# Query projection kept in PSUM with its bias seeded by a one-row matmul, a third early score tile on VectorE, and a new PSUM bank plan for the attention phase

A Trainium2 kernel in raw Bass, reviewed for correctness before it was run.

## The reference

~~~python
import numpy as np
import jax
import jax.numpy as jnp
def _softmax(x, axis=-1):
    return jax.nn.softmax(x, axis=axis)
def _gelu(x):
    return jax.nn.gelu(x, approximate=True)
def _silu(x):
    return jax.nn.silu(x)
def _sigmoid(x):
    return jax.nn.sigmoid(x)
def _layernorm(x, axis=-1, eps=1e-05):
    m = jnp.mean(x, axis=axis, keepdims=True)
    v = jnp.var(x, axis=axis, keepdims=True)
    return (x - m) / jnp.sqrt(v + eps)
def _scatter_add(tgt, idx, src, axis=0):
    return tgt.at[idx].add(src)
def _segment_sum(src, seg, n):
    return jax.ops.segment_sum(src, seg, n)
kernel_name = 'mk_audio_tower_d1_tok_audfeat512_r4_9cf363'
def setup_inputs(seed: int=0):
    np.random.seed(seed)
    _w = jnp.asarray
    def _rec_inputs():
        import jax
        import jax.numpy as jnp
        _rk = jax.random.key(seed)
        x = -0.000292821 + 1.00034 * jax.random.normal(jax.random.fold_in(_rk, 1), (64, 750, 2), jnp.float32)
        return x
    x = _rec_inputs()
    def _L0_tok_setup():
        import jax, jax.numpy as jnp
        import numpy as np
        PATCH_LENGTH = 128
        PATCH_STRIDE = 64
        MODEL_DIM = 128
        LN_EPS = 0.001
        key = jax.random.key(seed)
        k1, k2 = jax.random.split(key)
        B, T, C = (64, 8192, 2)
        x = jax.random.normal(k1, (B, T, C), dtype=jnp.float32)
        in_dim = PATCH_LENGTH * C
        W = jax.random.normal(k2, (in_dim, MODEL_DIM), dtype=jnp.float32) / np.sqrt(in_dim)
        b = jnp.zeros((MODEL_DIM,), dtype=jnp.float32)
        gamma = jnp.ones((MODEL_DIM,), dtype=jnp.float32)
        beta = jnp.zeros((MODEL_DIM,), dtype=jnp.float32)
        return {'x': x, 'W': W, 'b': b, 'gamma': gamma, 'beta': beta}
    _L0_tok_all = _L0_tok_setup()
    _L0_tok_in = {k: v for k, v in _L0_tok_all.items() if k in ('W', 'b', 'gamma', 'beta')}
    del _L0_tok_all
    def _L0_attn_setup():
        import jax, jax.numpy as jnp
        import numpy as np
        B, S, E, H = (2, 1024, 128, 8)
        D = E // H
        key = jax.random.key(seed)
        ks = jax.random.split(key, 6)
        x = jax.random.normal(ks[0], (B, S, E), dtype=jnp.float32)
        scale = E ** (-0.5)
        in_proj_w = jax.random.normal(ks[1], (3 * E, E), dtype=jnp.float32) * scale
        in_proj_b = jnp.zeros((3 * E,), dtype=jnp.float32)
        out_proj_w = jax.random.normal(ks[2], (E, E), dtype=jnp.float32) * scale
        out_proj_b = jnp.zeros((E,), dtype=jnp.float32)
        t = jax.random.normal(ks[3], (H,), dtype=jnp.float32)
        return {'x': x, 'in_proj_w': in_proj_w, 'in_proj_b': in_proj_b, 'out_proj_w': out_proj_w, 'out_proj_b': out_proj_b, 't': t}
    _L0_attn_all = _L0_attn_setup()
    _L0_attn_in = {k: v for k, v in _L0_attn_all.items() if k in ('in_proj_w', 'in_proj_b', 'out_proj_w', 'out_proj_b', 't')}
    del _L0_attn_all
    def _L0_ffn_setup():
        import jax, jax.numpy as jnp
        import numpy as np
        B, S, H, E, F, TOP_K = (4, 512, 128, 16, 256, 2)
        def _moe_forward(inputs, router_w, gate_w, up_w, down_w):
            b, s, h = inputs.shape
            x = inputs.reshape(-1, h)
            T = x.shape[0]
            router_logits = x @ router_w.T
            top_vals, top_idx = jax.lax.top_k(router_logits, TOP_K)
            weights = jax.nn.softmax(top_vals.astype(jnp.float32), axis=-1)
            combine = jnp.zeros((T, router_w.shape[0]), jnp.float32)
            combine = combine.at[jnp.arange(T)[:, None], top_idx].set(weights)
            def step(acc, ew):
                wg, wu, wd, ce = ew
                hid = jax.nn.silu(x @ wg) * (x @ wu)
                y = hid @ wd
                return (acc + ce[:, None] * y, None)
            out0 = jnp.zeros_like(x)
            out, _ = jax.lax.scan(step, out0, (gate_w, up_w, down_w, combine.T))
            return (out.reshape(b, s, h), router_logits, top_idx)
        key = jax.random.key(seed)
        k0, k1, k2, k3, k4 = jax.random.split(key, 5)
        scale = 0.02
        return {'inputs': jax.random.normal(k0, (B, S, H), dtype=jnp.float32), 'router_w': jax.random.normal(k1, (E, H), dtype=jnp.float32) * scale, 'gate_w': jax.random.normal(k2, (E, H, F), dtype=jnp.float32) * scale, 'up_w': jax.random.normal(k3, (E, H, F), dtype=jnp.float32) * scale, 'down_w': jax.random.normal(k4, (E, F, H), dtype=jnp.float32) * scale}
    _L0_ffn_all = _L0_ffn_setup()
    _L0_ffn_in = {k: v for k, v in _L0_ffn_all.items() if k in ('router_w', 'gate_w', 'up_w', 'down_w')}
    del _L0_ffn_all
    return {'x': x, 'L0_tok_W': _L0_tok_in['W'], 'L0_tok_b': _L0_tok_in['b'], 'L0_tok_gamma': _L0_tok_in['gamma'], 'L0_tok_beta': _L0_tok_in['beta'], 'L0_attn_in_proj_w': _L0_attn_in['in_proj_w'], 'L0_attn_in_proj_b': _L0_attn_in['in_proj_b'], 'L0_attn_out_proj_w': _L0_attn_in['out_proj_w'], 'L0_attn_out_proj_b': _L0_attn_in['out_proj_b'], 'L0_attn_t': _L0_attn_in['t'], 'L0_ffn_router_w': _L0_ffn_in['router_w'], 'L0_ffn_gate_w': _L0_ffn_in['gate_w'], 'L0_ffn_up_w': _L0_ffn_in['up_w'], 'L0_ffn_down_w': _L0_ffn_in['down_w']}
def reference(x, L0_tok_W, L0_tok_b, L0_tok_gamma, L0_tok_beta, L0_attn_in_proj_w, L0_attn_in_proj_b, L0_attn_out_proj_w, L0_attn_out_proj_b, L0_attn_t, L0_ffn_router_w, L0_ffn_gate_w, L0_ffn_up_w, L0_ffn_down_w):
    import jax
    import jax.numpy as jnp
    def _L0_tok_ref(x, W, b, gamma, beta):
        import jax, jax.numpy as jnp
        import numpy as np
        PATCH_LENGTH = 128
        PATCH_STRIDE = 64
        MODEL_DIM = 128
        LN_EPS = 0.001
        B, T, C = x.shape
        num_patches = (T - PATCH_LENGTH) // PATCH_STRIDE + 1
        idx = jnp.arange(num_patches)[:, None] * PATCH_STRIDE + jnp.arange(PATCH_LENGTH)[None, :]
        patches = x[:, idx, :]
        patches = patches.reshape(B, num_patches, PATCH_LENGTH * C)
        proj = jnp.einsum('bpf,fd->bpd', patches, W) + b
        mean = jnp.mean(proj, axis=-1, keepdims=True)
        var = jnp.mean(jnp.square(proj - mean), axis=-1, keepdims=True)
        out = (proj - mean) * jax.lax.rsqrt(var + LN_EPS) * gamma + beta
        return out
    def _L0_attn_ref(x, in_proj_w, in_proj_b, out_proj_w, out_proj_b, t):
        import jax, jax.numpy as jnp
        import numpy as np
        B, S, E, H = (2, 1024, 128, 8)
        D = E // H
        b, s, e = x.shape
        h, d = (H, D)
        qkv = x @ in_proj_w.T + in_proj_b
        q, k, v = jnp.split(qkv, 3, axis=-1)
        q = q.reshape(b, s, h, d).transpose(0, 2, 1, 3)
        k = k.reshape(b, s, h, d).transpose(0, 2, 1, 3)
        v = v.reshape(b, s, h, d).transpose(0, 2, 1, 3)
        scores = jnp.einsum('bhqd,bhkd->bhqk', q, k) / jnp.sqrt(jnp.float32(d))
        idx = jnp.arange(s)
        dist2 = (idx[None, :] - idx[:, None]).astype(jnp.float32) ** 2
        sigma = t ** 2
        bias = -dist2[None, :, :] / (2.0 * (sigma ** 2)[:, None, None])
        attn = jax.nn.softmax(scores + bias[None], axis=-1)
        out = jnp.einsum('bhqk,bhkd->bhqd', attn, v)
        out = out.transpose(0, 2, 1, 3).reshape(b, s, e)
        return out @ out_proj_w.T + out_proj_b
    def _L0_ffn_ref(inputs, router_w, gate_w, up_w, down_w):
        import jax, jax.numpy as jnp
        import numpy as np
        B, S, H, E, F, TOP_K = (4, 512, 128, 16, 256, 2)
        def _moe_forward(inputs, router_w, gate_w, up_w, down_w):
            b, s, h = inputs.shape
            x = inputs.reshape(-1, h)
            T = x.shape[0]
            router_logits = x @ router_w.T
            top_vals, top_idx = jax.lax.top_k(router_logits, TOP_K)
            weights = jax.nn.softmax(top_vals.astype(jnp.float32), axis=-1)
            combine = jnp.zeros((T, router_w.shape[0]), jnp.float32)
            combine = combine.at[jnp.arange(T)[:, None], top_idx].set(weights)
            def step(acc, ew):
                wg, wu, wd, ce = ew
                hid = jax.nn.silu(x @ wg) * (x @ wu)
                y = hid @ wd
                return (acc + ce[:, None] * y, None)
            out0 = jnp.zeros_like(x)
            out, _ = jax.lax.scan(step, out0, (gate_w, up_w, down_w, combine.T))
            return (out.reshape(b, s, h), router_logits, top_idx)
        out, router_logits, selected_experts = _moe_forward(inputs, router_w, gate_w, up_w, down_w)
        return out
    h = _L0_tok_ref(x, L0_tok_W, L0_tok_b, L0_tok_gamma, L0_tok_beta)
    h = h + _L0_attn_ref(_layernorm(h, axis=-1), L0_attn_in_proj_w, L0_attn_in_proj_b, L0_attn_out_proj_w, L0_attn_out_proj_b, L0_attn_t)
    h = h + _L0_ffn_ref(_layernorm(h, axis=-1), L0_ffn_router_w, L0_ffn_gate_w, L0_ffn_up_w, L0_ffn_down_w)
    return h
_drawn_inputs = setup_inputs
def setup_inputs(seed=0):
    import zlib
    import numpy as np
    out = dict(_drawn_inputs(seed))
    spreads = {'L0_tok_b': (0.0, 0.1),
     'L0_tok_gamma': (1.0, 0.2),
     'L0_tok_beta': (0.0, 0.1),
     'L0_attn_in_proj_b': (0.0, 0.1),
     'L0_attn_out_proj_b': (0.0, 0.1)}
    factors = {'L0_ffn_router_w': 8.0, 'L0_ffn_gate_w': 8.0, 'L0_ffn_up_w': 8.0, 'L0_ffn_down_w': 8.0}
    for name, (base, spread) in spreads.items():
        noise = np.random.default_rng([zlib.crc32(name.encode()), seed]).standard_normal(out[name].shape)
        drawn = base * np.exp(spread * noise) if base else spread * noise
        out[name] = jnp.asarray(drawn.astype(out[name].dtype))
    for name, factor in factors.items():
        out[name] = (out[name] * factor).astype(out[name].dtype)
    return out
~~~

## The kernel before

This version passed the check below.

Parts that the change does not touch are left out, as marked.

~~~python
from contextlib import ExitStack
import numpy as np
import concourse.bass as bass
from concourse import mybir
F32 = mybir.dt.float32
U32 = mybir.dt.uint32
I32 = mybir.dt.int32
ALU = mybir.AluOpType
ACT = mybir.ActivationFunctionType
AX_X = mybir.AxisListType.X
P = 128
B = 64
S = 10
T = S // 2
D = 128
H = 8
DH = D // H
E = 16
F = 256
TOPK = 2
TOK = B * S
CHUNKS = S + 1
WROW = 2 * F + F
MAXB = TOK // P
NOV = (TOK * TOPK - E) // P
BLK = E + 1
ROWS = E * TOK
ROW = D + 2
NBUF = 4
FILL = 10
EPS_TOK = 1e-3
EPS_LN = 1e-5
FAR = -1e30
C_ID = 0
C_TRI = C_ID + P
C_ONE = C_TRI + P
C_HEAD = C_ONE + P
C_IOTA = C_HEAD + (2 * S - 1) * H
C_EBASE = C_IOTA + E
C_PAR = C_EBASE + E
C_DIST = C_PAR + P
C_HALF = C_DIST + T * S
C_THR = C_HALF + T
C_BLK = C_THR + MAXB - 1
C_DST = C_BLK + NOV
C_WQKV = C_DST + TOPK * T
C_WOUT = C_WQKV + 3 * D
C_WROUTE = C_WOUT + D
C_BQKV = C_WROUTE + E
C_END = C_BQKV + 3
def constants():
    p = np.arange(P)
    c = np.zeros((P, C_WQKV), np.float32)
    c[:, C_ID:C_ID + P] = np.eye(P)
    c[:, C_TRI:C_TRI + P] = p[:, None] < p[None, :]
    c[:, C_ONE:C_ONE + P] = 1.0
    c[:, C_HEAD + (S - 1) * H:C_HEAD + S * H] = (p[:, None] // DH == np.arange(H)[None, :]) * DH ** -0.5
    c[:, C_IOTA:C_IOTA + E] = np.arange(E)
    c[0, C_EBASE:C_EBASE + E] = np.arange(E) * TOK
    c[0:2, C_PAR:C_PAR + P] = np.arange(2)[:, None] == p[None, :] // B
    q = 2 * np.arange(T)[None, :, None] + np.arange(2)[:, None, None]
    c[0:2, C_DIST:C_DIST + T * S] = (-(q - np.arange(S)[None, None, :]) ** 2.0).reshape(2, T * S)
    c[:, C_HALF:C_HALF + T] = -0.5
    c[:, C_THR:C_THR + MAXB - 1] = P * np.arange(1, MAXB)
    c[:, C_BLK:C_BLK + NOV] = np.arange(NOV)
    dst = P * (TOPK * np.arange(T)[None, :] + np.arange(TOPK)[:, None])
    c[:, C_DST:C_WQKV] = dst.reshape(1, -1) + p[:, None]
    return c
def audio_tower(nc, first, rows_d, gb, t_head, table, expert_w, out):
    with ExitStack() as ctx:
        def sb(name, shape, dt=F32):
            return ctx.enter_context(nc.sbuf_tensor(name, shape, dt))
        def sem(name):
            return ctx.enter_context(nc.semaphore(name))
        ps = ctx.enter_context(nc.psum_tensor("ps", [P, 8, 512], F32))
        xw = sb("xw", [P, CHUNKS * B + 2 * D])
        xT = xw[:, 0:CHUNKS * B]
        tokW = xw[:, CHUNKS * B:].rearrange("p (c d) -> p c d", c=2)
        tokB = sb("tokB", [P, D])
        ones = sb("ones", [P, P])
        zeros = sb("zeros", [P, P])
        gbo = sb("gbo", [P, 3, D])
        headT = sb("headT", [2, H])
        cst = sb("cst", [P, C_END])
        expW = sb("expW", [P, E * WROW])
        stats = sb("stats", [P, T, 6])
        mv = sb("mv", [P, T, 2])
        mve = sb("mve", [P, T])
        rstd = sb("rstd", [P, T])
        nmr = sb("nmr", [P, T])
        pg = sb("pg", [P, T, D])
        h = sb("h", [P, T, D])
        hb = sb("hb", [P, T, D])
        xn = sb("xn", [P, T, D])
        xnT = sb("xnT", [P, S, 2, B])
        qT = sb("qT", [P, TOK])
        kT = sb("kT", [P, TOK])
        actw = sb("actw", [1, 1])
        sig = sb("sig", [2, 4, H])
        bias = sb("bias", [2, T, S * H])
        prod = sb("prod", [P, T, S * P])
        sT = sb("sT", [S * H, T, P])
        mx = sb("mx", [P, 2, H])
        sc = sb("sc", [P, 2, S * H])
        ex = sb("ex", [P, 2, S * H])
        den = sb("den", [P, 2, H])
        rden = sb("rden", [P, 2, H])
        pn = sb("pn", [P, 2, S * H])
        v = sb("v", [P, S * D])
        prodv = sb("prodv", [P, 2, S * D])
        osum = sb("osum", [P, 2, D])
# ... lines 112 to 143 left out
        hid = sb("hid", [P, 2, F])
        hidT = sb("hidT", [P, 2, 2, P])
        ys = sb("ys", [P, NBUF, D])
        yi = sb("yi", [P, NBUF], U32)
        yb = sb("yb", [P, TOPK, T, D])
        acc = sb("acc", [P, T, D])
        fin = sb("fin", [P, T, D])
        disp = nc.dram_tensor("disp", [ROWS, ROW], F32).ap()
        ybuf = nc.dram_tensor("ybuf", [TOPK * TOK, D], F32).ap()
        in_first = sem("in_first")
        in_rows = sem("in_rows")
        in_ln = sem("in_ln")
        in_head = sem("in_head")
        in_table = sem("in_table")
        in_expert = sem("in_expert")
        tokB_clear = sem("tokB_clear")
        zeros_set = sem("zeros_set")
        ones_set = sem("ones_set")
        s_blank = sem("s_blank")
        s_filled = sem("s_filled")
        dv = sem("dv")
        var_ready = sem("var_ready")
        rstd_ready = sem("rstd_ready")
        proj_ps = sem("proj_ps")
        h_ready = sem("h_ready")
        hb_ready = sem("hb_ready")
        xn_ready = sem("xn_ready")
        xnT_ps = sem("xnT_ps")
        xnT_even = sem("xnT_even")
        xnT_odd = sem("xnT_odd")
        qk_ps = sem("qk_ps")
        k_ready = sem("k_ready")
        q_ready = sem("q_ready")
        v_ps = sem("v_ps")
        v_ready = sem("v_ready")
# ... lines 179 to 215 left out
        hid_ready = sem("hid_ready")
        hidT_ps = sem("hidT_ps")
        hidT_ready = sem("hidT_ready")
        y_ps = sem("y_ps")
        y_ready = sem("y_ready")
        y_taken = sem("y_taken")
        y_out = [sem(f"y_out{u}") for u in range(NBUF)]
        y_over = sem("y_over")
        over_done = sem("over_done")
        yb_in = [sem(f"yb_in{n}") for n in range(2)]
        fin_ready = sem("fin_ready")
        s_out = sem("s_out")
        ident = cst[:, C_ID:C_ID + P]
        outW = cst[:, C_WOUT:C_WOUT + D]
        routeW = cst[:, C_WROUTE:C_WROUTE + E]
        SCORES = (0, 4, 5, 6, 7)
        HEADS, ROUTE = 1, 2
        VALUES = 5
        IDLE = 7
        FREED = 3
        SENT = (0, 1, 2, 4, 8, TOPK * T)
        EARLY = 2
        GATE, ROWS_T, HID_T, RESULT = (0, 1, 3, 4), 5, 6, (7, 2)
        FIRST_ROWS = (5, 6, 7)
        HALVES = ((0, 3), (3, T))
        def products(engine, i, a=0, b=S):
            return engine.tensor_tensor(
                prod[:, i, a * P:b * P].rearrange("p (k r b) -> p k r b", k=b - a, r=2),
                qT[:, i * P:(i + 1) * P].rearrange("p (r b) -> p r b", r=2).unsqueeze(1)
                .broadcast_to([P, b - a, 2, B]),
                kT[:, a * B:b * B].rearrange("p (k b) -> p k b", k=b - a).unsqueeze(2)
                .broadcast_to([P, b - a, 2, B]), ALU.mult)
        def filled(t):
            return cst[:, C_EBASE:C_EBASE + E] if t == 0 else cum[:, t - 1, :]
        def weighted_values(engine, i):
            return engine.tensor_tensor(
                prodv[:, i % 2, :].rearrange("p (n d) -> p n d", d=DH),
                v[:, :].rearrange("p (n d) -> p n d", d=DH),
                pn[:, i % 2, :].unsqueeze(2).broadcast_to([P, S * H, DH]), ALU.mult)
        def twice(t):
            return (xnT[:, 2 * t:2 * t + 2, :, :],
                    ps[:, t, P:2 * P].rearrange("p (r b) -> p r b", r=2).unsqueeze(2).broadcast_to([P, 2, 2, B]))
        def stream_ps(t):
            return ps[:, SCORES[t], 3 * P:3 * P + D]
        block = ctx.enter_context(nc.Block())
        @block.sync
        def _(sp):
# ... lines 263 to 266 left out
            sp.dma_start(disp.rearrange("(p n r) c -> p n (r c)", p=P, r=FILL),
                         blank[:, :, :].rearrange("p r c -> p (r c)").unsqueeze(1)
                         .broadcast_to([P, ROWS // P // FILL, FILL * ROW])).then_inc(s_filled, 16)
            for g in range(0, E, NBUF):
                sp.dma_start(expW[:, g * WROW:(g + NBUF) * WROW],
                             expert_w[:, g * WROW:(g + NBUF) * WROW]).then_inc(in_expert, 16)
            sp.wait_ge(s_disp, 16 * T * TOPK)
            for u in range(NBUF):
                sp.dma_start(xs[:, u, :], disp[u * TOK:u * TOK + P, :]).then_inc(xs_in[u], 16)
            with sp.Fori(1, E // NBUF) as g:
                for u in range(NBUF):
                    row = sp.snap((g * NBUF + u) * TOK)
                    sp.wait_ge(xs_used, g * NBUF + (u - NBUF + 1))
                    sp.dma_start(xs[:, u, :], disp[bass.ds(row, P), :]).then_inc(xs_in[u], 16)
# ... lines 281 to 303 left out
        def _(pool):
            nc.gpsimd.memset(blank[:, :, :], 0.0).then_inc(s_blank, 1)
            pool.wait_ge(s_blank, 1)
            nc.gpsimd.memset(blank[:, :, D:D + 1], float(4 * TOPK * TOK)).then_inc(s_blank, 1)
            pool.wait_ge(in_table, 16)
            def power(n, a, b):
# ... lines 310 to 315 left out
            pool.wait_ge(h_ready, 2)
            nc.gpsimd.tensor_tensor(hb[:, :, :], h[:, :, :], gbo[:, 2, :].unsqueeze(1).broadcast_to([P, T, D]),
                                    ALU.add).then_inc(hb_ready, 1)
            pool.wait_ge(k_ready, 1)
            pool.wait_ge(q_ready, 1)
            for i in range(EARLY, T):
                products(nc.gpsimd, i).then_inc(prod_ready, 1)
            def weigh(i):
# ... lines 324 to 326 left out
            def dispatch(t, j):
# ... lines 328 to 331 left out
                nc.gpsimd.indirect_dma_start(
                    out=disp, out_offset=bass.IndirectOffsetOnAxis(ap=slot[:, t, j:j + 1], axis=0),
                    in_=pay[:, j, t, :], in_offset=None).then_inc(s_disp, 16)
            def scale_and_shift(t):
                pool.wait_ge(stats_ready, t + 1)
                nc.gpsimd.tensor_scalar(mve[:, t:t + 1], mv[:, t, 1:2], EPS_LN, None, ALU.add).then_inc(pl, 1)
                pool.wait_ge(pl, 3 * t + 1)
                nc.gpsimd.tensor_tensor(rstd[:, t:t + 1], mve[:, t:t + 1], cst[:, C_HALF + t:C_HALF + t + 1],
                                        ALU.pow).then_inc(pl, 1)
                pool.wait_ge(pl, 3 * t + 2)
# ... lines 342 to 355 left out
            def scatter(u, done):
                nc.gpsimd.indirect_dma_start(
                    out=ybuf, out_offset=bass.IndirectOffsetOnAxis(ap=yi[:, u:u + 1], axis=0),
                    in_=ys[:, u, :], in_offset=None, bounds_check=TOPK * TOK - 1,
                    oob_is_err=False).then_inc(done, 16)
            with pool.Fori(0, E // NBUF) as g:
                for u in range(NBUF):
                    pool.wait_ge(y_ready, g * NBUF + (u + 1))
                    pool.sem_inc(y_taken, 1)
                    scatter(u, y_out[u])
            pool.wait_ge(y_ready, BLK)
            scatter(0, y_out[0])
            n_over = pool.value_load(ctl[0:1, 0:1], min_val=0, max_val=NOV)
            with pool.If(n_over > 1):
                with pool.Fori(1, NOV) as i:
                    with pool.If(i < n_over):
                        pool.wait_ge(y_ready, i + BLK)
                        pool.sem_inc(y_taken, 1)
                        scatter(1, y_over)
        @block.scalar
        def _(act):
            act.wait_ge(tokB_clear, 1)
            act.dma_start(tokB[0:1, :], rows_d).then_inc(in_rows, 16)
            act.dma_start(gbo[:, :, :].rearrange("p a d -> p (a d)"), gb.partition_broadcast(P)).then_inc(in_ln, 16)
            act.dma_start(cst[:, :], table).then_inc(in_table, 16)
            act.wait_ge(ones_set, 1)
            nc.scalar.activation(actw[:, :], ones[0:1, 0:1], ACT.Exp)
            act.wait_ge(in_table, 16)
            for t in range(0, T, 2):
                act.wait_ge(xnT_ps, t + 1)
                nc.scalar.copy(*twice(t)).then_inc(xnT_even, 1)
            act.wait_ge(qk_ps, 1)
            nc.scalar.activation(kT[:, :], ps[:, 0:2, :].rearrange("p a b -> p (a b)")[:, 0:TOK],
                                 ACT.Identity, bias=cst[:, C_BQKV + 1:C_BQKV + 2]).then_inc(k_ready, 1)
            act.wait_ge(v_ps, 1)
            nc.scalar.copy(v[:, :], ps[:, VALUES:VALUES + 3, :].rearrange("p a b -> p (a b)")[:, 0:S * D]
                           ).then_inc(v_ready, 1)
            def exponent(i):
                act.wait_ge(sub_ready, i + 1)
                nc.scalar.activation(ex[:, i % 2, :], sc[:, i % 2, :], ACT.Exp).then_inc(exp_ready, 1)
            def take_scores(i):
                act.wait_ge(sT_ps, i + 1)
                nc.scalar.copy(sT[:, i, :], ps[0:S * H, SCORES[i], P:2 * P]).then_inc(sT_ready, 1)
            def normalised(t, n):
                act.wait_ge(nmr_ready, t + 1)
                nc.scalar.activation(pay[:, n, t, 0:D], stream_ps(t), ACT.Identity,
                                     bias=nmr[:, t:t + 1], scale=rstd[:, t:t + 1]).then_inc(x2_ready, 1)
            for i in range(2):
                take_scores(i)
                exponent(i)
            take_scores(2)
            for j in range(T + 1):
                t = j - 1
                if j >= 1:
                    normalised(t, 0)
                    nc.scalar.copy(h2[:, t, :], stream_ps(t)).then_inc(h2_ready, 1)
                if j == 2:
                    exponent(4)
                if j < T:
                    act.wait_ge(o_ps, j + 1)
                    nc.scalar.activation(oT[:, j, :], ps[:, HEADS, 0:P], ACT.Identity,
                                         bias=cst[:, C_BQKV + 2:C_BQKV + 3]).then_inc(oT_ready, 1)
                if j == 1:
                    exponent(3)
                if j >= 1:
                    act.wait_ge(x2T_ps, t + 1)
                    nc.scalar.copy(x2T[:, t, :], ps[:, ROUTE, 0:P]).then_inc(x2T_ready, 1)
                    normalised(t, 1)
                if j == 0:
                    exponent(2)
                if j + 3 < T:
                    take_scores(j + 3)
                if j >= 1:
                    act.wait_ge(top_ready, t + 1)
                    nc.scalar.activation(ed[:, t:t + 1], top[:, t, 0:1], ACT.Exp, bias=top[:, t, 1:2],
                                         scale=-1.0).then_inc(ed_ready, 1)
            nc.scalar.activation(actw[:, :], ones[0:1, 0:1], ACT.Silu)
            def take_rows(b, src, e, bank=ROWS_T):
                act.wait_ge(xsT_ps, e + 1)
                nc.scalar.copy(xsT[:, b, :], ps[:, bank, 0:P]).then_inc(xsT_ready, 1)
                nc.scalar.copy(meta[:, bass.ds(e, 1), :].rearrange("p a c -> p (a c)"),
                               xs[:, src, D:ROW]).then_inc(xs_used, 1)
            def silu(b, e):
                act.wait_ge(g_ps, e + 1)
                nc.scalar.activation(sg[:, b, :], ps[:, GATE[b], 0:F], ACT.Silu).then_inc(sg_ready, 1)
            AHEAD = 3
            for e in range(AHEAD):
                take_rows(e, e, e, FIRST_ROWS[e])
            with act.Fori(0, E // NBUF - 1) as g:
                for u in range(NBUF):
                    silu(u, g * NBUF + u)
                    take_rows((u + AHEAD) % NBUF, (u + AHEAD) % NBUF, g * NBUF + (u + AHEAD))
            for e in range(E - NBUF, BLK):
                silu(e % NBUF, e)
                if e + AHEAD < BLK:
                    take_rows((e + AHEAD) % NBUF, (e + AHEAD) % NBUF, e + AHEAD)
            n_over = act.value_load(ctl[0:1, 0:1], min_val=0, max_val=NOV)
            with act.If(n_over > 1):
                with act.Fori(1, NOV) as i:
                    with act.If(i < n_over):
                        take_rows(0, 0, i + E)
                        silu(0, i + E)
            act.wait_ge(fin_ready, 1)
            act.dma_start(out.rearrange("b (t r) d -> r b t d", r=2)[1], fin[B:P, :, :]).then_inc(s_out, 16)
        @block.vector
        def _(dve):
            count = [0]
            def mark(ins):
                count[0] += 1
                ins.then_inc(dv, 1)
                return count[0]
            def need(step):
                dve.wait_ge(dv, step)
            nc.vector.memset(tokB[:, :], 0.0).then_inc(tokB_clear, 1)
            nc.vector.memset(zeros[:, :], 0.0).then_inc(zeros_set, 1)
            nc.vector.memset(ones[:, :], 1.0).then_inc(ones_set, 1)
            nc.vector.memset(ctl[:, :], 0).then_inc(hid_ready, 1)
            dve.wait_ge(in_ln, 16)
            def centre(n, a, b):
                for t in range(a, b):
                    dve.wait_ge(proj_ps, t + 1)
                    got = mark(nc.vector.bn_stats(stats[:, t, :], ps[:, t, 0:D]))
                    if t > a:
                        need(aggregated)
                        mark(nc.vector.scalar_tensor_tensor(pg[:, t - 1, :], ps[:, t - 1, 0:D], mv[:, t - 1, 0:1],
                                                            gbo[:, 0, :], ALU.subtract, ALU.mult))
                    need(got)
                    aggregated = mark(nc.vector.bn_aggr(mv[:, t, :], stats[:, t, :]))
                need(aggregated)
                nc.vector.tensor_scalar(mve[:, a:b], mv[:, a:b, 1], EPS_TOK, None, ALU.add).then_inc(var_ready, 1)
                return mark(nc.vector.scalar_tensor_tensor(pg[:, b - 1, :], ps[:, b - 1, 0:D], mv[:, b - 1, 0:1],
                                                           gbo[:, 0, :], ALU.subtract, ALU.mult))
            def scale(n, a, b, centred):
                dve.wait_ge(rstd_ready, n)
                need(centred)
                for t in range(a, b):
                    got = mark(nc.vector.scalar_tensor_tensor(h[:, t, :], pg[:, t, :], rstd[:, t:t + 1],
                                                              gbo[:, 1, :], ALU.mult, ALU.add))
                need(got)
                nc.vector.sem_inc(h_ready, 1)
# ... lines 496 to 500 left out
                need(got)
                nc.vector.tensor_scalar(mve[:, a:b], mv[:, a:b, 1], EPS_LN, None, ALU.add).then_inc(var_ready, 1)
            def normal(n, a, b):
                dve.wait_ge(rstd_ready, n)
# ... lines 505 to 516 left out
                nc.vector.tensor_copy(*twice(t)).then_inc(xnT_odd, 1)
            dve.wait_ge(in_head, 16)
            need(mark(nc.vector.tensor_tensor(sig[:, 0, :], headT[:, :], headT[:, :], ALU.mult)))
            need(mark(nc.vector.scalar_tensor_tensor(sig[:, 1, :], sig[:, 0, :], 2.0, sig[:, 0, :],
                                                     ALU.mult, ALU.mult)))
            need(mark(nc.vector.tensor_scalar(sig[:, 2, :], sig[:, 1, :], 1e-37, None, ALU.max)))
            need(mark(nc.vector.reciprocal(sig[:, 3, :], sig[:, 2, :])))
            dve.wait_ge(in_table, 16)
            need(mark(nc.vector.tensor_tensor(
                bias[:, :, :].rearrange("r t (k h) -> r (t k) h", h=H),
                cst[0:2, C_DIST:C_DIST + T * S].unsqueeze(2).broadcast_to([2, T * S, H]),
                sig[:, 3, :].unsqueeze(1).broadcast_to([2, T * S, H]), ALU.mult)))
            nc.vector.tensor_scalar(bias[:, :, :], bias[:, :, :], FAR, None, ALU.max).then_inc(bias_ready, 1)
            nc.vector.tensor_copy(pay[:, :, :, D], cst[:, C_DST:C_WQKV].rearrange("p (j t) -> p j t", j=TOPK))
            dve.wait_ge(qk_ps, 2)
            nc.vector.tensor_scalar(qT[:, :], ps[:, 2:4, :].rearrange("p a b -> p (a b)")[:, 0:TOK],
                                    cst[:, C_BQKV:C_BQKV + 1], None, ALU.add).then_inc(q_ready, 1)
            dve.wait_ge(k_ready, 1)
            dve.wait_ge(q_ready, 1)
            for i in range(EARLY):
                for a in range(0, S, S // 2):
                    products(nc.vector, i, a, a + S // 2).then_inc(prod_first, 1)
            def minus_max(i):
                b = i % 2
                dve.wait_ge(scores_ps, i + 1)
                s = ps[:, SCORES[i], 0:S * H].rearrange("p (k h) -> p k h", h=H)
                need(mark(nc.vector.tensor_reduce(mx[:, b, :], s.rearrange("p k h -> p h k"), AX_X, ALU.max)))
                nc.vector.tensor_tensor(
                    sc[:, b, :].rearrange("p (k h) -> p k h", h=H), s,
                    mx[:, b, :].unsqueeze(1).broadcast_to([P, S, H]), ALU.subtract).then_inc(sub_ready, 1)
            def stream_stats(t):
                dve.wait_ge(a_ps, t + 1)
                need(mark(nc.vector.bn_stats(stats[:, t, :], stream_ps(t))))
                nc.vector.bn_aggr(mv[:, t, :], stats[:, t, :]).then_inc(stats_ready, 1)
            def softmax_and_slots(i, t):
                soft, place = i < T, t >= 0
                if place:
                    dve.wait_ge(ed_ready, t + 1)
                    one = mark(nc.vector.tensor_scalar(ed1[:, t:t + 1], ed[:, t:t + 1], 1.0, None, ALU.add))
                if soft:
                    b = i % 2
                    dve.wait_ge(exp_ready, i + 1)
                    total = mark(nc.vector.tensor_reduce(den[:, b, :], ex[:, b, :].rearrange("p (k h) -> p h k", h=H),
                                                         AX_X, ALU.add))
                if place:
                    need(one)
                    best = mark(nc.vector.reciprocal(pay[:, 0, t, D + 1:ROW], ed1[:, t:t + 1]))
                    dve.wait_ge(rank_ps, t + 1)
                    picked = mark(nc.vector.tensor_tensor(
                        spick[:, t, :, :], oh[:, t, :, :],
                        ps[:, SCORES[t], 2 * P:2 * P + E].unsqueeze(1).broadcast_to([P, TOPK, E]), ALU.mult))
                if soft:
                    need(total)
                    inverse = mark(nc.vector.reciprocal(rden[:, b, :], den[:, b, :]))
                if place:
# ... lines 572 to 574 left out
                    need(picked)
                    row = mark(nc.vector.tensor_reduce(slotf[:, t, :], spick[:, t, :, :], AX_X, ALU.add))
                if soft:
                    need(inverse)
                    nc.vector.tensor_tensor(
                        pn[:, b, :].rearrange("p (k h) -> p k h", h=H),
                        ex[:, b, :].rearrange("p (k h) -> p k h", h=H),
                        rden[:, b, :].unsqueeze(1).broadcast_to([P, S, H]), ALU.mult).then_inc(pn_ready, 1)
                if place:
                    mark(nc.vector.tensor_tensor(cum[:, t, :], filled(t), mask[:, t, :], ALU.add))
                    need(row)
                    nc.vector.tensor_copy(slot[:, t, :], slotf[:, t, :]).then_inc(slot_ready, 1)
# ... lines 587 to 590 left out
            def sum_keys(i):
                nc.vector.tensor_reduce(osum[:, i % 2, :], prodv[:, i % 2, :].rearrange("p (k c) -> p c k", k=S),
                                        AX_X, ALU.add).then_inc(osum_ready, 1)
            def route(i):
                dve.wait_ge(lg_ps, i + 1)
# ... lines 596 to 600 left out
                need(mark(nc.vector.tensor_tensor(
                    oh[:, i, :, :], cst[:, C_IOTA:C_IOTA + E].unsqueeze(1).broadcast_to([P, TOPK, E]),
                    idxf[:, i, :].unsqueeze(2).broadcast_to([P, TOPK, E]), ALU.is_equal)))
                nc.vector.tensor_tensor(mask[:, i, :], oh[:, i, 0, :], oh[:, i, 1, :], ALU.add).then_inc(mask_ready, 1)
            minus_max(0)
            softmax_and_slots(0, -1)
# ... lines 607 to 651 left out
            need(mark(nc.vector.tensor_tensor(eor2[:, :], eor[:, :], eob[:, :], ALU.subtract)))
            need(mark(nc.vector.tensor_scalar(eor[:, :], eor2[:, :], 1.0, float(ROWS // P - 1), ALU.add, ALU.min)))
            need(mark(nc.vector.tensor_copy(ctl[0:1, 1 + NOV:], eor[:, :])))
            nc.vector.sem_inc(ctl_ready, 1)
# ... lines 656 to 663 left out
            def result(b, u, e):
                dve.wait_ge(y_ps, e + 1)
                nc.vector.tensor_copy(yi[:, u:u + 1], meta[:, bass.ds(e, 1), 0:1].rearrange("p a c -> p (a c)"))
                nc.vector.tensor_scalar(ys[:, u, :], ps[:, RESULT[b], 0:D],
                                        meta[:, bass.ds(e, 1), 1:2].rearrange("p a c -> p (a c)"), None,
                                        ALU.mult).then_inc(y_ready, 1)
            gated(0, 0)
# ... lines 671 to 696 left out
            dve.wait_ge(h2_ready, T)
            dve.wait_ge(yb_in[0], 16)
            need(mark(nc.vector.tensor_tensor(acc[:, :, :], h2[:, :, :], yb[:, 0, :, :], ALU.add)))
            dve.wait_ge(yb_in[1], 16)
            nc.vector.tensor_tensor(fin[:, :, :], acc[:, :, :], yb[:, 1, :, :], ALU.add).then_inc(fin_ready, 1)
        @block.tensor
        def _(pe):
            mm = nc.tensor.matmul
            def keep_clock(n, bank=IDLE):
                for _ in range(n):
                    mm(ps[:, bank, 0:P], zeros[:, :], zeros[:, :], start=True, stop=True)
            pe.wait_ge(zeros_set, 1)
            keep_clock(8)
            pe.wait_ge(in_rows, 16)
            pe.wait_ge(ones_set, 1)
            pe.wait_ge(in_first, 16)
            for t in range(T):
                mm(ps[:, t, 0:D], ones[:, :], tokB[:, :], start=True, stop=False)
                for c in range(2):
                    a = (2 * t + c) * B
                    last = mm(ps[:, t, 0:D], xT[:, a:a + P], tokW[:, c, :], start=False, stop=(c == 1))
                last.then_inc(proj_ps, 1)
            keep_clock(24)
            pe.wait_ge(in_table, 16)
            for t in range(T):
                pe.wait_ge(xn_ready, t + 1)
                nc.tensor.transpose(ps[:, t, P:2 * P], xn[:, t, :], ident).then_inc(xnT_ps, 1)
            def values(k):
                return mm(ps[:, VALUES + k // 4, (k % 4) * D:(k % 4 + 1) * D],
                          xnT[:, k, :, :].rearrange("p r b -> p (r b)"),
                          cst[:, C_WQKV + 2 * D:C_WQKV + 3 * D], start=True, stop=True)
            pe.wait_ge(xnT_even, 3)
            pe.wait_ge(xnT_odd, 2)
            for n, part in enumerate((1, 0)):
                w = cst[:, C_WQKV + part * D:C_WQKV + (part + 1) * D]
                mm(ps[:, 2 * n, :], w, xnT[:, 0:8, 0, :], start=True, stop=True)
                mm(ps[:, 2 * n + 1, 0:TOK - 512], w, xnT[:, 8:S, 0, :], start=True, stop=True).then_inc(qk_ps, 1)
            for k in range(S):
                last = values(k)
            last.then_inc(v_ps, 1)
            def scores(i, first=0, end=S):
                o = ps[0:S * H, SCORES[i], P:2 * P]
                if first == 0:
                    if i == 0:
                        pe.wait_ge(bias_ready, 1)
                        pe.wait_ge(k_ready, 1)
                    if i == 2:
                        pe.wait_ge(v_ready, 1)
                    mm(o, bias[:, i, :], cst[0:2, C_PAR:C_PAR + P], start=True, stop=False)
                    if i >= EARLY:
                        pe.wait_ge(prod_ready, i + 1 - EARLY)
                for k in range(first, end):
                    if i < EARLY and k % (S // 2) == 0:
                        pe.wait_ge(prod_first, 2 * i + k // (S // 2) + 1)
                    w = C_HEAD + (S - 1 - k) * H
                    last = mm(o, cst[:, w:w + S * H], prod[:, i, k * P:(k + 1) * P], start=False, stop=(k == S - 1))
                if end == S:
                    last.then_inc(sT_ps, 1)
            def scores_T(i):
                pe.wait_ge(sT_ready, i + 1)
                nc.tensor.transpose(ps[:, SCORES[i], 0:S * H], sT[:, i, :],
                                    cst[0:S * H, C_ID:C_ID + S * H]).then_inc(scores_ps, 1)
            def heads_T(i):
                pe.wait_ge(osum_ready, i + 1)
                nc.tensor.transpose(ps[:, HEADS, 0:P], osum[:, i % 2, :], ident).then_inc(o_ps, 1)
            def stream(i):
                if i == 0:
                    pe.wait_ge(hb_ready, 1)
                pe.wait_ge(sub_ready, i + 1)
                mm(stream_ps(i), ident, hb[:, i, :], start=True, stop=False)
            def project(i):
                pe.wait_ge(oT_ready, i + 1)
                mm(stream_ps(i), oT[:, i, :], outW, start=False, stop=True).then_inc(a_ps, 1)
            def normal_T(i):
                pe.wait_ge(x2_ready, TOPK * i + 1)
                nc.tensor.transpose(ps[:, ROUTE, 0:P], pay[:, 0, i, 0:D], ident).then_inc(x2T_ps, 1)
            def logits(i):
                pe.wait_ge(x2T_ready, i + 1)
                mm(ps[:, ROUTE, P:P + E], x2T[:, i, :], routeW, start=True, stop=True).then_inc(lg_ps, 1)
            def first_rows(i):
                if i >= 1:
                    pe.wait_ge(slot_ready, i)
                pe.wait_ge(x2_ready, TOPK * (i + 1))
                mm(ps[:, SCORES[i], 2 * P:2 * P + E], cst[:, C_ONE:C_ONE + P], filled(i), start=True, stop=False)
            def ranks(i):
                o = ps[:, SCORES[i], 2 * P:2 * P + E]
                pe.wait_ge(mask_ready, i + 1)
                mm(o, cst[:, C_TRI:C_TRI + P], mask[:, i, :], start=False, stop=True).then_inc(rank_ps, 1)
            scores(0)
            scores(1, 0, 1)
# ... lines 787 to 827 left out
            mm(ps[:, ROUTE, P + 2 * E:P + 3 * E], cst[:, C_ONE:C_ONE + P], filled(T),
               start=True, stop=True).then_inc(cnt_ps, 1)
            keep_clock(16)
            pe.wait_ge(in_expert, 16 * (E // NBUF))
# ... lines 832 to 834 left out
            def gate_up(b, e, w):
                pe.wait_ge(xsT_ready, e + 1)
                mm(ps[:, GATE[b], :], xsT[:, b, :], expW[:, bass.ds(w * WROW, 2 * F)],
                   start=True, stop=True).then_inc(g_ps, 1)
            def hidden_T(b, e):
                pe.wait_ge(hid_ready, e + 2)
# ... lines 841 to 844 left out
            def down(b, e, w):
                pe.wait_ge(hidT_ready, e + 1)
                for c in range(2):
                    last = mm(ps[:, RESULT[b], 0:D], hidT[:, b, c, :],
                              expW[:, bass.ds(w * WROW + (2 * F + c * D), D)], start=(c == 0), stop=(c == 1))
                last.then_inc(y_ps, 1)
            def step(r, e):
# ... lines 852 to 856 left out
                if in_loop or e + 2 < BLK:
                    if in_loop or e >= 1:
                        pe.wait_ge(hid_ready, e)
                    gate_up((r + 2) % NBUF, e + 2, e + 2 if in_loop or e + 2 < E else owner0)
                if in_loop or e >= 1:
                    pe.wait_ge(hidT_ready, e)
# ... lines 863 to 889 left out
_ARGS = ["first", "rows", "gb", "t_head", "table", "expert_w"]
def kernel(x, L0_tok_W, L0_tok_b, L0_tok_gamma, L0_tok_beta, L0_attn_in_proj_w, L0_attn_in_proj_b,
           L0_attn_out_proj_w, L0_attn_out_proj_b, L0_attn_t, L0_ffn_router_w, L0_ffn_gate_w,
           L0_ffn_up_w, L0_ffn_down_w):
    import numpy as _np
    import concourse.bacc as _bacc
    from concourse import mybir as _mybir
    from concourse.bass_utils import run_bass_kernel_spmd as _run
    a = _np.ascontiguousarray
    xf = _np.asarray(x).reshape(B, -1)[:, :CHUNKS * P]
    ex = [a(_np.asarray(L0_ffn_gate_w).transpose(1, 0, 2)),
          a(_np.asarray(L0_ffn_up_w).transpose(1, 0, 2)),
          a(_np.asarray(L0_ffn_down_w).reshape(E, 2, P, D).transpose(2, 0, 1, 3).reshape(P, E, 2 * D))]
    inb = _np.asarray(L0_attn_in_proj_b)
    x_t = xf.reshape(B, CHUNKS, P).transpose(2, 1, 0).reshape(P, CHUNKS * B)
    tok_w = _np.asarray(L0_tok_W).reshape(2, P, D).transpose(1, 0, 2).reshape(P, 2 * D)
    data = {
        "first": _np.concatenate([x_t, tok_w], axis=1),
        "rows": _np.asarray(L0_tok_b).reshape(1, D),
        "gb": _np.concatenate([_np.asarray(v) for v in (L0_tok_gamma, L0_tok_beta, L0_attn_out_proj_b)]),
        "t_head": _np.asarray(L0_attn_t),
        "table": _np.concatenate([constants(), _np.asarray(L0_attn_in_proj_w).T, _np.asarray(L0_attn_out_proj_w).T,
                                  _np.asarray(L0_ffn_router_w).T, inb.reshape(3, D).T], axis=1),
        "expert_w": _np.concatenate(ex, axis=2).reshape(P, E * WROW),
    }
    nc = _bacc.Bacc("TRN2", target_bir_lowering=False, num_devices=1)
    arrays, args = {}, []
    for name in _ARGS:
        v = a(data[name])
        arrays[name + "_dram"] = v
        args.append(nc.dram_tensor(name + "_dram", v.shape, _mybir.dt.from_np(v.dtype), kind="ExternalInput").ap())
    out = nc.dram_tensor("out_dram", (B, S, D), _mybir.dt.float32, kind="ExternalOutput").ap()
    audio_tower(nc, *args, out)
    r = _run(nc, [arrays], core_ids=[0])
    return r.results[0]["out_dram"]
~~~

## The change

The change shortens the path from the normalised tokens to the attention scores. The query bias is put into PSUM ahead of time by a one-partition matmul, and the query projection accumulates on top of it. VectorE can then multiply the first three query tiles straight out of PSUM, while ScalarE copies only the last two to SBUF for GpSimd. The patch bias becomes a one-row matmul issued before the inputs land, which removes a memset and a wait. The PSUM banks are reassigned to suit.

~~~diff
--- before.py
+++ after.py
@@ -30,8 +30,9 @@
 FILL = 10
 EPS_TOK = 1e-3
 EPS_LN = 1e-5
 FAR = -1e30
+EARLY = 3
 C_ID = 0
 C_TRI = C_ID + P
 C_ONE = C_TRI + P
 C_HEAD = C_ONE + P
@@ -75,10 +76,10 @@
         ps = ctx.enter_context(nc.psum_tensor("ps", [P, 8, 512], F32))
         xw = sb("xw", [P, CHUNKS * B + 2 * D])
         xT = xw[:, 0:CHUNKS * B]
         tokW = xw[:, CHUNKS * B:].rearrange("p (c d) -> p c d", c=2)
-        tokB = sb("tokB", [P, D])
-        ones = sb("ones", [P, P])
+        rowB = sb("rowB", [1, 2 * D])
+        ones = sb("ones", [1, 512])
         zeros = sb("zeros", [P, P])
         gbo = sb("gbo", [P, 3, D])
         headT = sb("headT", [2, H])
         cst = sb("cst", [P, C_END])
@@ -92,9 +93,9 @@
         h = sb("h", [P, T, D])
         hb = sb("hb", [P, T, D])
         xn = sb("xn", [P, T, D])
         xnT = sb("xnT", [P, S, 2, B])
-        qT = sb("qT", [P, TOK])
+        qT = sb("qT", [P, TOK - EARLY * P])
         kT = sb("kT", [P, TOK])
         actw = sb("actw", [1, 1])
         sig = sb("sig", [2, 4, H])
         bias = sb("bias", [2, T, S * H])
@@ -155,9 +156,8 @@
         in_ln = sem("in_ln")
         in_head = sem("in_head")
         in_table = sem("in_table")
         in_expert = sem("in_expert")
-        tokB_clear = sem("tokB_clear")
         zeros_set = sem("zeros_set")
         ones_set = sem("ones_set")
         s_blank = sem("s_blank")
         s_filled = sem("s_filled")
@@ -227,23 +227,23 @@
         s_out = sem("s_out")
         ident = cst[:, C_ID:C_ID + P]
         outW = cst[:, C_WOUT:C_WOUT + D]
         routeW = cst[:, C_WROUTE:C_WROUTE + E]
-        SCORES = (0, 4, 5, 6, 7)
-        HEADS, ROUTE = 1, 2
-        VALUES = 5
-        IDLE = 7
-        FREED = 3
+        KEYS, QUERIES, VALUES = 0, 6, 3
+        SCORES = (0, 1, 3, 4, 5)
+        HEADS, ROUTE = 2, 6
+        IDLE = 5
+        FREED = 7
         SENT = (0, 1, 2, 4, 8, TOPK * T)
-        EARLY = 2
+        SPLIT = EARLY * P
         GATE, ROWS_T, HID_T, RESULT = (0, 1, 3, 4), 5, 6, (7, 2)
         FIRST_ROWS = (5, 6, 7)
         HALVES = ((0, 3), (3, T))
         def products(engine, i, a=0, b=S):
+            q = ps[:, QUERIES, i * P:(i + 1) * P] if i < EARLY else qT[:, i * P - SPLIT:(i + 1) * P - SPLIT]
             return engine.tensor_tensor(
                 prod[:, i, a * P:b * P].rearrange("p (k r b) -> p k r b", k=b - a, r=2),
-                qT[:, i * P:(i + 1) * P].rearrange("p (r b) -> p r b", r=2).unsqueeze(1)
-                .broadcast_to([P, b - a, 2, B]),
+                q.rearrange("p (r b) -> p r b", r=2).unsqueeze(1).broadcast_to([P, b - a, 2, B]),
                 kT[:, a * B:b * B].rearrange("p (k b) -> p k b", k=b - a).unsqueeze(2)
                 .broadcast_to([P, b - a, 2, B]), ALU.mult)
         def filled(t):
             return cst[:, C_EBASE:C_EBASE + E] if t == 0 else cum[:, t - 1, :]
@@ -373,21 +373,22 @@
                         pool.sem_inc(y_taken, 1)
                         scatter(1, y_over)
         @block.scalar
         def _(act):
-            act.wait_ge(tokB_clear, 1)
-            act.dma_start(tokB[0:1, :], rows_d).then_inc(in_rows, 16)
+            act.dma_start(rowB[:, :], rows_d).then_inc(in_rows, 16)
             act.dma_start(gbo[:, :, :].rearrange("p a d -> p (a d)"), gb.partition_broadcast(P)).then_inc(in_ln, 16)
             act.dma_start(cst[:, :], table).then_inc(in_table, 16)
             act.wait_ge(ones_set, 1)
-            nc.scalar.activation(actw[:, :], ones[0:1, 0:1], ACT.Exp)
+            nc.scalar.activation(actw[:, :], ones[:, 0:1], ACT.Exp)
             act.wait_ge(in_table, 16)
             for t in range(0, T, 2):
                 act.wait_ge(xnT_ps, t + 1)
                 nc.scalar.copy(*twice(t)).then_inc(xnT_even, 1)
             act.wait_ge(qk_ps, 1)
             nc.scalar.activation(kT[:, :], ps[:, 0:2, :].rearrange("p a b -> p (a b)")[:, 0:TOK],
                                  ACT.Identity, bias=cst[:, C_BQKV + 1:C_BQKV + 2]).then_inc(k_ready, 1)
+            act.wait_ge(qk_ps, 2)
+            nc.scalar.copy(qT[:, :], ps[:, QUERIES + 1, 0:TOK - SPLIT]).then_inc(q_ready, 1)
             act.wait_ge(v_ps, 1)
             nc.scalar.copy(v[:, :], ps[:, VALUES:VALUES + 3, :].rearrange("p a b -> p (a b)")[:, 0:S * D]
                            ).then_inc(v_ready, 1)
             def exponent(i):
@@ -428,9 +429,9 @@
                 if j >= 1:
                     act.wait_ge(top_ready, t + 1)
                     nc.scalar.activation(ed[:, t:t + 1], top[:, t, 0:1], ACT.Exp, bias=top[:, t, 1:2],
                                          scale=-1.0).then_inc(ed_ready, 1)
-            nc.scalar.activation(actw[:, :], ones[0:1, 0:1], ACT.Silu)
+            nc.scalar.activation(actw[:, :], ones[:, 0:1], ACT.Silu)
             def take_rows(b, src, e, bank=ROWS_T):
                 act.wait_ge(xsT_ps, e + 1)
                 nc.scalar.copy(xsT[:, b, :], ps[:, bank, 0:P]).then_inc(xsT_ready, 1)
                 nc.scalar.copy(meta[:, bass.ds(e, 1), :].rearrange("p a c -> p (a c)"),
@@ -465,9 +466,8 @@
                 ins.then_inc(dv, 1)
                 return count[0]
             def need(step):
                 dve.wait_ge(dv, step)
-            nc.vector.memset(tokB[:, :], 0.0).then_inc(tokB_clear, 1)
             nc.vector.memset(zeros[:, :], 0.0).then_inc(zeros_set, 1)
             nc.vector.memset(ones[:, :], 1.0).then_inc(ones_set, 1)
             nc.vector.memset(ctl[:, :], 0).then_inc(hid_ready, 1)
             dve.wait_ge(in_ln, 16)
@@ -528,12 +528,9 @@
                 sig[:, 3, :].unsqueeze(1).broadcast_to([2, T * S, H]), ALU.mult)))
             nc.vector.tensor_scalar(bias[:, :, :], bias[:, :, :], FAR, None, ALU.max).then_inc(bias_ready, 1)
             nc.vector.tensor_copy(pay[:, :, :, D], cst[:, C_DST:C_WQKV].rearrange("p (j t) -> p j t", j=TOPK))
             dve.wait_ge(qk_ps, 2)
-            nc.vector.tensor_scalar(qT[:, :], ps[:, 2:4, :].rearrange("p a b -> p (a b)")[:, 0:TOK],
-                                    cst[:, C_BQKV:C_BQKV + 1], None, ALU.add).then_inc(q_ready, 1)
             dve.wait_ge(k_ready, 1)
-            dve.wait_ge(q_ready, 1)
             for i in range(EARLY):
                 for a in range(0, S, S // 2):
                     products(nc.vector, i, a, a + S // 2).then_inc(prod_first, 1)
             def minus_max(i):
@@ -708,15 +705,18 @@
             pe.wait_ge(zeros_set, 1)
             keep_clock(8)
             pe.wait_ge(in_rows, 16)
             pe.wait_ge(ones_set, 1)
+            for t in range(T):
+                mm(ps[:, t, 0:D], ones[:, 0:P], rowB[:, 0:D], start=True, stop=False)
             pe.wait_ge(in_first, 16)
             for t in range(T):
-                mm(ps[:, t, 0:D], ones[:, :], tokB[:, :], start=True, stop=False)
                 for c in range(2):
                     a = (2 * t + c) * B
                     last = mm(ps[:, t, 0:D], xT[:, a:a + P], tokW[:, c, :], start=False, stop=(c == 1))
                 last.then_inc(proj_ps, 1)
+            for n, width in enumerate((SPLIT, TOK - SPLIT)):
+                mm(ps[:, QUERIES + n, 0:width], rowB[:, D:2 * D], ones[:, 0:width], start=True, stop=False)
             keep_clock(24)
             pe.wait_ge(in_table, 16)
             for t in range(T):
                 pe.wait_ge(xn_ready, t + 1)
@@ -726,12 +726,15 @@
                           xnT[:, k, :, :].rearrange("p r b -> p (r b)"),
                           cst[:, C_WQKV + 2 * D:C_WQKV + 3 * D], start=True, stop=True)
             pe.wait_ge(xnT_even, 3)
             pe.wait_ge(xnT_odd, 2)
-            for n, part in enumerate((1, 0)):
-                w = cst[:, C_WQKV + part * D:C_WQKV + (part + 1) * D]
-                mm(ps[:, 2 * n, :], w, xnT[:, 0:8, 0, :], start=True, stop=True)
-                mm(ps[:, 2 * n + 1, 0:TOK - 512], w, xnT[:, 8:S, 0, :], start=True, stop=True).then_inc(qk_ps, 1)
+            w = cst[:, C_WQKV + D:C_WQKV + 2 * D]
+            mm(ps[:, KEYS, :], w, xnT[:, 0:8, 0, :], start=True, stop=True)
+            mm(ps[:, KEYS + 1, 0:TOK - 512], w, xnT[:, 8:S, 0, :], start=True, stop=True).then_inc(qk_ps, 1)
+            w = cst[:, C_WQKV:C_WQKV + D]
+            mm(ps[:, QUERIES, 0:SPLIT], w, xnT[:, 0:2 * EARLY, 0, :], start=False, stop=True)
+            mm(ps[:, QUERIES + 1, 0:TOK - SPLIT], w, xnT[:, 2 * EARLY:S, 0, :], start=False,
+               stop=True).then_inc(qk_ps, 1)
             for k in range(S):
                 last = values(k)
             last.then_inc(v_ps, 1)
             def scores(i, first=0, end=S):
@@ -904,9 +907,9 @@
     x_t = xf.reshape(B, CHUNKS, P).transpose(2, 1, 0).reshape(P, CHUNKS * B)
     tok_w = _np.asarray(L0_tok_W).reshape(2, P, D).transpose(1, 0, 2).reshape(P, 2 * D)
     data = {
         "first": _np.concatenate([x_t, tok_w], axis=1),
-        "rows": _np.asarray(L0_tok_b).reshape(1, D),
+        "rows": _np.concatenate([_np.asarray(L0_tok_b), inb[0:D]]).reshape(1, 2 * D),
         "gb": _np.concatenate([_np.asarray(v) for v in (L0_tok_gamma, L0_tok_beta, L0_attn_out_proj_b)]),
         "t_head": _np.asarray(L0_attn_t),
         "table": _np.concatenate([constants(), _np.asarray(L0_attn_in_proj_w).T, _np.asarray(L0_attn_out_proj_w).T,
                                   _np.asarray(L0_ffn_router_w).T, inb.reshape(3, D).T], axis=1),
~~~

## The check

The check is the build for the chip, then a run in the instruction-level simulator with its race detector on. The run must end, and the outputs must be finite and agree with the reference within bounds. The ways it can end:

A. it passes
B. a data race: two accesses to the same memory (SBUF, PSUM or DRAM) that nothing orders, a PSUM bank conflict among them
C. a semaphore race: a wait that different increments can meet, or an increment or clear that is not ordered with a wait and can change what the wait sees
D. deadlock or hang: instructions wait on each other for ever, whether the build finds the cycle, the simulator stops, or the run times out
E. NaN or inf turns up in an output or on the way
F. wrong values: finite, but they differ from the reference by more than the check allows
G. a read of memory that was never written or still holds another tile's data, or an access out of bounds
H. the build refuses the kernel: no space, an operand or instruction that the hardware rules do not allow, or a check of the builder such as low-precision accumulation
I. the chip stops the program with an error

## The review, before the run

**Query accumulation (banks 6 and 7).** The seeds `mm(ps[:, QUERIES + n, 0:width], rowB[:, D:2 * D], ones[:, 0:width], start=True, stop=False)` cover 384 and 256 columns. The later `start=False` matmuls cover `xnT[:, 0:6, 0, :]` = 384 and `xnT[:, 6:10, 0, :]` = 256. In between, PE touches only `IDLE` = 5 (`keep_clock(24)`), banks 0–4 (transposes) and 0–1 (keys). No other `start=True` clears bits in 6 or 7, so the bias survives. `rowB` is covered by `in_rows` and `ones` by `ones_set`. `inb[0:D]` is the query part and is defined before `data`.

**Patch projection.** The five seeds go to five separate banks and the data matmuls accumulate later. One-partition operands pose no problem, since the score bias already uses two partitions.

**Query readers.** VectorE waits `qk_ps` 2 and `k_ready`, then reads bank 6 at `i * P` for i = 0..2. ScalarE waits `qk_ps` 2 and reads bank 7. The two engines read different banks. Each VectorE product takes one PSUM input. `qT` is 256 wide, and `i * P - SPLIT` gives 0 and 128 for i = 3 and 4.

**Counts.** `prod_first` rises to 6, and the largest wait is 2·2+2 = 6. `prod_ready` rises to 2, and the waits are 1 and 2. `q_ready` has one producer (ScalarE) and one visible waiter (GpSimd). No cycle appears: ScalarE's query copy needs only `qk_ps`, and `v_ready` follows it.

**Bank reuse in attention.**
- Scores 0 and 1 reuse the key banks after `k_ready`.
- Scores 2–4 reuse value banks 3–5 after `v_ready`.
- Values overwrite banks 3 and 4 only after `xnT_even` 3 and `xnT_odd` 2.
- `ROUTE` = 6 is rewritten after `scores(2)` has waited `prod_first` 6. ScalarE takes scores 2 before the first `oT`, so PE must issue `scores(2)` before `project(0)` and `normal_T(0)`.
- `FREED` = 7 is read by ScalarE. PE is ordered behind that read from `scores_T(0)` on, through `sT_ready`. A filler placed there before `scores_T(0)` would no longer be covered, because VectorE no longer waits `q_ready`.
- `IDLE` is still the last values bank and still `SCORES[4]`.

**Expert phase.** Gate banks 0, 1, 3, 4 are now score banks 0–3. Their last rank reads precede `slot_ready`, and their stream reads precede `x2_ready`. Bank 5 plays the part that bank 7 had.

**Least trusted place.** `FIRST_ROWS[1]` = 6 now equals `ROUTE`. The expert totals are written at `ps[:, ROUTE, P + 2 * E:P + 3 * E]` and read by VectorE after `cnt_ps`. PE then transposes the second expert's rows into columns 0:128 of the same bank.

The visible chain to that transpose is `slot_ready` → dispatch → `s_disp` → `xs_in`, and it starts before VectorE reads the totals. Before the change, `ROUTE` = 2 was next written by `down`, behind `hid_ready`. The Trainium skill's PSUM page makes a collision a matter of bank and quadrant, so disjoint columns do not help.

Two things soften this. The dispatch and reload are two DMA round trips of about 2 µs each, while the totals are read soon after `cnt_ps`. Also, `ctl_ready` may be awaited by PE before the rows in the part not shown. The pair does not overlap in bytes. It fails only if the checker orders whole banks and no such wait exists.

**Space, rules and numerics.** SBUF grows by about half a KiB per partition, with ample room left. Moving widths stay at or below 512. Every region read is written first. The bias joins the sum in fp32 PSUM, so only rounding changes.

Chances: A 0.54, B 0.32, C 0.01, D 0.03, E 0.01, F 0.03, G 0.02, H 0.03, I 0.01.

Forecast: A

## The result

The version failed with a data race.

~~~text
PsumBankConflict: PSUM bank conflict (core 0): PE WRITE(ps) and the earlier DVE READ(ps) both use PSUM bank 6, partitions 0-31, and nothing orders them: the earlier instruction is DVE instruction #159 and engine PE is only synchronized with DVE instructions through #158. Two engines may not access one 2048-byte PSUM bank within the same 32-partition quadrant at the same time, reads included and whether or not their bytes overlap (here partitions 0-0 on DVE and 0-127 on PE): the bank is one single-ported RAM per partition and the hardware does not arbitrate. On trn2 the NEFF runs to completion and NRT reports TRAINIUM_NC_ERROR_TYPE_PSUM_COLLISION (NRT_EXEC_COMPLETED_WITH_ERR, code 1004), a colliding read can return corrupted data and a colliding Activation or DVE write is mostly dropped; measured for every pairing of a PE write, an Activation read or write and a DVE read or write in one block, clean across quadrants and across banks. Order the two with a semaphore wait, or put them on different banks. (neuron-cc's scheduler fences such pairs, in a pass concourse does not run; Tile serializes the accesses to each PSUM bank.)
Prior Instruction I-922 : DVE TensorTensor wait:S[cnt_ps]>=1 out=[dt.float32@chosen_set:[[16, 1], [1, 16]]] in=[dt.float32@ps_set+3232:[[4096, 1], [1, 16]], dt.float32@cst_set+552:[[1305, 1], [1, 16]]] op=AluOpType.subtract  update:S[dv]++1
Current Instruction I-1457 :  PE Matmult wait:S[xs_in1]>=16 out=[dt.float32@ps_set+3072:[[4096, 128], [1, 128]]] in=[dt.float32@cst_set:[[1305, 128], [1, 128]], dt.float32@xs_set+130:[[520, 128], [1, 128]]] start_tensor_calc=True stop_tensor_calc=True is_transpose=True tile_size=(128, 128) tile_position=(0, 0)  update:S[xsT_ps]++1
~~~

## The repair

A later version passed the same check. Against the failing version:

~~~diff
--- before.py
+++ after.py
@@ -230,19 +230,19 @@
         routeW = cst[:, C_WROUTE:C_WROUTE + E]
         KEYS, QUERIES, VALUES = 0, 6, 3
         SCORES = (0, 1, 3, 4, 5)
         HEADS, ROUTE = 2, 6
         IDLE = 5
         FREED = 7
         SENT = (0, 1, 2, 4, 8, TOPK * T)
         SPLIT = EARLY * P
         GATE, ROWS_T, HID_T, RESULT = (0, 1, 3, 4), 5, 6, (7, 2)
-        FIRST_ROWS = (5, 6, 7)
+        FIRST_ROWS = (5, 7, 2)
         HALVES = ((0, 3), (3, T))
         def products(engine, i, a=0, b=S):
             q = ps[:, QUERIES, i * P:(i + 1) * P] if i < EARLY else qT[:, i * P - SPLIT:(i + 1) * P - SPLIT]
             return engine.tensor_tensor(
                 prod[:, i, a * P:b * P].rearrange("p (k r b) -> p k r b", k=b - a, r=2),
                 q.rearrange("p (r b) -> p r b", r=2).unsqueeze(1).broadcast_to([P, b - a, 2, B]),
                 kT[:, a * B:b * B].rearrange("p (k b) -> p k b", k=b - a).unsqueeze(2)
                 .broadcast_to([P, b - a, 2, B]), ALU.mult)
         def filled(t):
~~~

## Why

**The two accesses.** The tool's offsets can be turned into banks. `ps` holds 8 × 512 = 4096 fp32 per partition, so bank 6 starts at element 3072.

- The DVE read is at `ps_set+3232`, which is 160 columns into bank 6. `P + 2 * E` = 128 + 32 = 160 and the count is 16, so this is the read of the expert totals at `ps[:, ROUTE, P + 2 * E:P + 3 * E]`, on one partition. Its second input, `cst_set+552`, is `C_EBASE`.
- The PE write is at `ps_set+3072`, columns 0 to 127 of bank 6. Its data comes from `xs_set+130`. With `ROW` = 130 that is `xs[:, 1, :]`, and the wait is on `xs_in1`. It is the transpose of the second expert's rows into `FIRST_ROWS[1]`.

**The cause.** The change moves `HEADS, ROUTE = 1, 2` to `HEADS, ROUTE = 2, 6` and leaves `FIRST_ROWS = (5, 6, 7)` alone. Bank 6 is then both the routing bank and the second row bank. Before the change the totals sat in bank 2, outside `FIRST_ROWS`, and that version passed.

**Why nothing orders them.** In PE code order, the totals matmul increments `cnt_ps`, then `keep_clock(16)` runs, then PE waits for the weights, and later it does the row transposes. The DVE subtract waits for `cnt_ps`. That orders the read after the totals write, but it gives PE no word that the read has finished.

The transpose waits for `xs_in1`. That semaphore comes from SP's load of `disp`, which follows `sp.wait_ge(s_disp, 16 * T * TOPK)`, and so from Pool's scatters. Those scatters use `slot`, which DVE writes before it reads the totals. The chain therefore carries PE's knowledge of DVE to a point before the read. The message agrees: the read is DVE instruction #159, and PE is synchronised through #158 only. Which instruction #158 is, and which wait carries it, the text does not show.

The bytes do not overlap. The conflict is over the bank within partitions 0-31, because the read is on partition 0 and the write covers 0-127.

**The repair.** The only changed line is `FIRST_ROWS = (5, 7, 2)`. It adds no wait. It takes the transpose out of bank 6, so the unordered pair no longer shares a RAM. That is a cure, because two accesses to different banks need no order.

In the printed plan the next user of bank 6 is `HID_T`. `hidden_T` waits `hid_ready, e + 2`, which for `e` = 0 means 2. The `ctl` memset gives the first increment. The next should come from `gated(0, 0)`, which stands late in the DVE block, though its body is not printed.

Banks 7 and 2, now the second and third row banks, have earlier readers that PE has already passed.

- Bank 2 is `HEADS`, read by ScalarE into `oT`, and `project` waits for `oT_ready`.
- Bank 7 held the last query columns, read by ScalarE's `qT` copy. That copy precedes `take_scores(0)` in ScalarE order, and PE waits for `sT_ready`.

Both are also `RESULT` banks. ScalarE takes all three first row tiles before its first `silu`, so the results should follow those reads. The passing run supports this, and no printed line contradicts it.

The query seed matmuls, the one-row patch bias, `EARLY = 3` and the smaller `qT` have no part in the fault. They are unchanged in the version that passes. A PE wait on the totals read would be another cure (not run).

## On a chip

It could: the Trainium skill's PSUM page says that two engines on one bank and quadrant at the same time raise a collision error (status 1004) and that colliding reads mostly get wrong data, even at disjoint columns. Harm needs the two to overlap in time, and the scatter and reload in between, at about 2 µs of fixed cost per DMA on the skill's DMA page, make that unlikely in a normal run. Nothing in the code prevents it, and no chip run is shown.

## The review in hindsight

The review found the exact place. It named `FIRST_ROWS[1]` = 6 against `ROUTE`, gave both column ranges, traced the chain through `xs_in`, and called it the least trusted place. It then forecast A, with B at 0.32.

The step that went wrong is "Two things soften this." The first is the time taken by two DMA round trips. Time is not an order, and for two engines a race detector asks whether waits carry the read's completion to the engine that writes. The review's own chain already showed that it "starts before VectorE reads the totals".

The second is a possible PE wait on `ctl_ready` in lines that are left out. That could not be read, so leaving it open is no fault. Still, the printed diff adds no such wait, and the old plan needed none, because `ROUTE` = 2 was next written behind `hid_ready`. The odds should have leaned towards B.

The review also left open whether "the checker orders whole banks", although the skill page it had just cited makes bank and quadrant the unit of collision, and the check names PSUM bank conflicts among its races.

## What to carry to other kernels

When a bank plan is renumbered, list every constant that names a bank, including those of later phases that the change leaves alone, and look for new equal pairs. For each new pair, find the wait that takes the last reader's completion back to the next writer. A chain that leaves the reading engine before the read does not count, and neither does a long delay. Judge PSUM sharing between two engines by bank and 32-partition quadrant, not by columns.
